# A change to a kernel

A Trainium2 kernel in raw Bass. Each change is traced through the code before it is run; then its result is given, and at the end why.

## The inputs

From the reference program:

~~~python
kernel_name = 'mk_seq_postln_d1_jaxref_r2_e5f0d8'
~~~

The reference program's inputs, by name, type and shape:

~~~text
L0_attn_x: float32 [2, 4096, 512]
L0_attn_h_filter: float32 [4, 512]
L0_attn_g_filter: float32 [4, 512]
L0_attn_h_synth: float32 [4, 512]
L0_attn_g_synth: float32 [4, 512]
L0_attn_norm_gamma: float32 [512]
L0_attn_norm_beta: float32 [512]
L0_ffn_w_gate: int32 [1536, 512]
L0_ffn_w_up: int32 [1536, 512]
L0_ffn_w_down: int32 [512, 1536]
~~~

## The kernel

This version passes the check below. Parts that the changes do not touch are left out, as marked.

~~~python
from contextlib import ExitStack
import concourse.bass as bass
from concourse import mybir
P = 128
BATCHES, SEQ, C = 2, 4096, 512
HID = 1536
NC = C // P
NH = HID // P
TOK = 1024
PER_BATCH = SEQ // TOK
ITERS = BATCHES * PER_BATCH
BLK = 512
SUBS = TOK // P
DSUB = BLK // P
M1 = TOK // 2
M2 = TOK // 4
XW = TOK + 6
LW = M1 + 2
QW = M2 + 3
HEAD = 32
LN_EPS = 1e-5
ATTN_EPS = 1e-6
X1_SCALE = 2048.0
H_SCALE = 0.125
WSCALE = 1.0 / 127.0
PIECES = 12
PW = HID
# ... lines 28 to 30 left out
ALU = mybir.AluOpType
ACT = mybir.ActivationFunctionType
H0, G0, S0, T0 = 0, 4, 8, 12
S12, S01, S23, T12, T01, T23 = 16, 17, 18, 19, 20, 21
NCOEF = 22
NEXT, NOW, ANA = "next iteration", "this iteration", "analysis"
BESIDE = {
# ... lines 38 to 57 left out
    (1, 3): [(NEXT, "synth1a", 3)],
    (1, 5): [(NEXT, "synth1b", 3), (ANA, "band2", 0)],
    (1, 6): [(ANA, "band2", 1)],
    (1, 7): [(NEXT, "norm1", 0), (ANA, "band2", 2)],
    (1, 8): [(NEXT, "norm2", 0), (NEXT, "normq", 0), (NEXT, "norm1", 1), (ANA, "band2", 3), (ANA, "exp", 0)],
    (1, 9): [(NEXT, "normx", 0), (NEXT, "norm2", 1), (NEXT, "normq", 1), (NEXT, "norm1", 2)],
    (1, 10): [(NEXT, "norm3", 0), (NEXT, "normx", 1), (NEXT, "norm2", 2), (NEXT, "normq", 2),
              (NEXT, "norm1", 3), (ANA, "keys", 0)],
    (1, 11): [(NEXT, "norm3", 1), (NEXT, "normx", 2), (NEXT, "norm2", 3), (NEXT, "normq", 3)],
    (1, 12): [(NEXT, "norm3", 2), (NEXT, "normx", 3), (ANA, "turn", 0), (ANA, "turn", 1), (ANA, "turn", 2),
              (ANA, "turn", 3)],
    (1, 13): [(ANA, "kv", 0), (NEXT, "norm3", 3), (ANA, "blocks", 0)],
    (1, 14): [(NEXT, "norm1", 4)],
    (1, 15): [(NEXT, "norm1", 5)],
}
OPEN_A, OPEN_B = [("low1", 0)], [("low1", 1), ("band2", 0), ("band2", 1), ("band2", 2), ("band2", 3), ("exp", 0)]
CLOSE = [("keys", 0), ("turn", 0), ("turn", 1), ("turn", 2), ("turn", 3), ("kv", 0)]
FIRST_MIX = [("high1", 0), ("dens", 0), ("high1", 1), ("attend", 0)]
for _c in range(NC):
    FIRST_MIX += [("synth2", _c)] + ([("attend", _c + 1)] if _c + 1 < NC else []) + \
                 [("synth1a", _c), ("synth1b", _c)]
FIRST_NORM = []
for _s in range(7):
    FIRST_NORM += ([("norm3", _s - 3)] if 0 <= _s - 3 < 4 else []) + ([("normx", _s - 2)] if 0 <= _s - 2 < 4 else []) + \
                  ([("norm2", _s - 1), ("normq", _s - 1)] if 0 <= _s - 1 < 4 else []) + \
                  ([("norm1", _s)] if _s < 6 else [])
N_HIGH1, N_LOW1, N_BAND2, N_SYN2, N_SYN1, N_KEYS, N_BLOCKS = 8, 8, 7, 9, 10, 5, 5
AHEAD = PER_BATCH + 1
HEADS = C // HEAD
def mixer_ffn(nc, x_tok, x_chan, taps, gamma, beta, edge, weights, identity, block_mask, head_mask, head_spread,
              out):
    q_dram = nc.dram_tensor("q_scratch", [P, BATCHES, NC, SEQ // 4 + 3], F32, kind="Internal").ap()
    h2_dram = nc.dram_tensor("h2_scratch", [P, BATCHES, NC, SEQ // 4 + 3], F32, kind="Internal").ap()
    with ExitStack() as ctx:
        def sb(name, shape, dt=F32):
            return ctx.enter_context(nc.sbuf_tensor(name, shape, dt))
        def sem(name):
            return ctx.enter_context(nc.semaphore(name))
        w16 = sb("w16", [P, PIECES * PW], F16)
        coef = sb("coef", [P, NC, NCOEF])
# ... lines 98 to 100 left out
        ident = sb("ident", [P, P])
# ... lines 102 to 105 left out
        xa = sb("xa", [P, NC, XW])
        l1 = sb("l1", [P, NC, LW])
        l2 = sb("l2", [P, NC, M2])
        h2 = sb("h2", [P, NC, M2])
        keys = sb("keys", [P, NC, M2])
# ... lines 111 to 141 left out
        h_f = sb("h_f", [P, 2, BLK])
# ... lines 143 to 145 left out
        ps_gu = [[ctx.enter_context(nc.psum_tensor(f"ps_{n}{k}", [P, BLK], F32)) for n in ("gate", "up")]
                 for k in range(2)]
        ps_d = [ctx.enter_context(nc.psum_tensor(f"ps_down{k}", [P, C], F32)) for k in range(2)]
        ps_x = ctx.enter_context(nc.psum_tensor("ps_x", [P, 512], F32))
        ps_y = ctx.enter_context(nc.psum_tensor("ps_y", [P, 512], F32))
        ld_const, zero_pads = sem("ld_const"), sem("zero_pads")
        ld_w = [sem(f"ld_w{n}") for n in range(3)]
        ld_xa = [sem(f"ld_xa{c}") for c in range(NC)]
        ld_xb, ld_q, ld_h2 = sem("ld_xb"), sem("ld_q"), sem("ld_h2")
        ld_xt = [sem(f"ld_xt{n}") for n in range(4)]
        st_q, st_h2 = sem("st_q"), sem("st_h2")
        st_out = [sem(f"st_out{t}") for t in range(DSUB)]
        set_dve, set_pool, coef_ready, w_cast = sem("set_dve"), sem("set_pool"), sem("coef_ready"), sem("w_cast")
        sums_zero = sem("sums_zero")
        l1_first, band2_first, low1_step, band2_step = (sem("l1_first"), sem("band2_first"), sem("low1_step"),
                                                        sem("band2_step"))
        exp_done, keys_step, turned, turn_out = sem("exp_done"), sem("keys_step"), sem("turned"), sem("turn_out")
        kv_ready, kv_added, blocks_step = sem("kv_ready"), sem("kv_added"), sem("blocks_step")
        h1_first, low_first, high1_step = sem("h1_first"), sem("low_first"), sem("high1_step")
        den_ready, den_step, qk_ready, rden_out, att_done = (sem("den_ready"), sem("den_step"), sem("qk_ready"),
                                                             sem("rden_out"), sem("att_done"))
        syn2_step, syn1_step = sem("syn2_step"), sem("syn1_step")
        s_ready, s_stats, s_mv, s_centred = sem("s_ready"), sem("s_stats"), sem("s_mv"), sem("s_centred")
        var1_eps, rstd1, x_beta = sem("var1_eps"), sem("rstd1"), sem("x_beta")
        r_ready, nmean2, r_squares, var2, rstd2, shift2 = (sem("r_ready"), sem("nmean2"), sem("r_squares"),
                                                           sem("var2"), sem("rstd2"), sem("shift2"))
        x1_ready, x1_turned, x1_hi_ready, x1_lo_ready = (sem("x1_ready"), sem("x1_turned"), sem("x1_hi_ready"),
                                                         sem("x1_lo_ready"))
        gu_ready, silu_done, h_mul, hi_done, lo_done = (sem("gu_ready"), sem("silu_done"), sem("h_mul"),
                                                        sem("hi_done"), sem("lo_done"))
        d_ready, z_done, nmean3, z_squares = sem("d_ready"), sem("z_done"), sem("nmean3"), sem("z_squares")
        var3, rstd3, shift3, out_done = sem("var3"), sem("rstd3"), sem("shift3"), sem("out_done")
        def hold(eng, semaphore, value):
            eng.wait_ge(semaphore, value)
            eng.nop(nofuse=True)
        def before(steps):
            def run(names, index, batch):
                for name, n in names:
                    if name in steps:
                        steps[name](index, batch, n)
            return run
        def first(index):
            return isinstance(index, int) and index == 0
        def iterations(eng, body):
            with eng.Fori(0, 2) as i:
                body(i, 0, True, False)
            body(2, 0, True, True)
            body(3, 0, False, True)
            with eng.Fori(PER_BATCH, ITERS - 1) as i:
                body(i, 1, False, False)
            body(ITERS - 1, 1, False, True)
        def beside(b, k, i, batch, analysis, last, steps):
            for which, name, n in BESIDE.get((b, k), []):
                if name not in steps:
                    continue
                if which is NOW:
                    steps[name](i, batch, n)
                elif which is NEXT and not (last and batch == 1):
                    steps[name](i + 1, batch + (1 if last and not analysis else 0), n)
                elif which is ANA and analysis and (name != "blocks" or last):
                    steps[name](i + AHEAD, 1, n)
        block = ctx.enter_context(nc.Block())
        @block.sync
        def _(sp):
            def load_xa(a, c):
                sp.dma_start(xa[:, c, :], x_chan[:, bass.ds(a, 1), c, :]).then_inc(ld_xa[c], 16)
            def low1(a, batch, p):
                if isinstance(a, int) and a == ITERS - 1:
                    return
                hold(sp, low1_step, (2 * a + p) * N_LOW1 + 6)
                load_xa(a + 1, 2 * p)
                load_xa(a + 1, 2 * p + 1)
            def keys_store(a, batch, _):
                at = (a - PER_BATCH * batch) * M2 + 1
                hold(sp, band2_step, (a + 1) * NC * N_BAND2)
                sp.dma_start(h2_dram[:, batch, :, bass.ds(at, M2)], h2[:, :, :]).then_inc(st_h2, 16)
                hold(sp, keys_step, (a + 1) * N_KEYS)
                sp.dma_start(q_dram[:, batch, :, bass.ds(at, M2)], keys[:, :, :]).then_inc(st_q, 16)
            def load_xb(j):
                sp.dma_start(xb[:, :, :], x_chan[:, bass.ds(j, 1), :, :].rearrange("p a c n -> p (a c) n")
                             ).then_inc(ld_xb, 16)
            def load_bands(j, batch):
                at = (j - PER_BATCH * batch) * M2
                hold(sp, st_q, 16 * PER_BATCH * (batch + 1))
                hold(sp, st_h2, 16 * PER_BATCH * (batch + 1))
                sp.dma_start(q_in[:, :, :], q_dram[:, batch, :, bass.ds(at, QW)]).then_inc(ld_q, 16)
                sp.dma_start(h2_in[:, :, :], h2_dram[:, batch, :, bass.ds(at, QW)]).then_inc(ld_h2, 16)
            def load_xt(j, t):
                sp.dma_start(xt[:, t % 4, :], x_tok[bass.ds(j * TOK + t * P, P), :]).then_inc(ld_xt[t % 4], 16)
            def after_norm2(j, batch, t):
                if isinstance(j, int) and j == ITERS - 1 and t >= 4:
                    return
                hold(sp, r_ready, SUBS * j + t + 1)
                load_xt(j + (t + 4) // SUBS, (t + 4) % SUBS)
            def load_weights(a):
                for n in range(3):
                    if not first(a):
                        hold(sp, w_cast, 3 * a)
                    sp.dma_start(stage[:, n * PW:(n + 1) * PW], weights[:, bass.ds((a * 3 + n) * PW, PW)]
                                 ).then_inc(ld_w[n], 16)
            steps = {"low1": low1, "keys": keys_store, "norm2": after_norm2}
            run = before(steps)
            for c in range(NC):
                load_xa(0, c)
            for dst, src in ((coef[:, :, 0:16], taps), (edge_sb[:, :], edge), (ident[:, :], identity),
                             (mask[:, :], block_mask), (head_of[:, :, :], head_mask),
                             (spread[:, :, :], head_spread), (gamma_b[:, :], gamma), (beta_b[:, :], beta)):
                sp.dma_start(dst, src).then_inc(ld_const, 16)
            hold(sp, set_dve, 1)
            for dram in (q_dram, h2_dram):
                for at, width in ((0, 1), (SEQ // 4 + 1, 2)):
                    sp.dma_start(dram[:, :, :, at:at + width], zeros[:, 0:8 * width].rearrange(
                        "p (b c w) -> p b c w", b=BATCHES, c=NC), allow_slow_non_contiguous=True
                        ).then_inc(zero_pads, 16)
            load_xb(0)
            run(OPEN_A, 0, 0)
            load_weights(0)
            run(OPEN_B, 0, 0)
            def analysis(a):
                run(OPEN_A, a, 0)
                load_weights(a)
                run(CLOSE, a - 1, 0)
                run(OPEN_B, a, 0)
            analysis(1)
            with sp.Fori(2, PER_BATCH) as a:
                analysis(a)
            run(OPEN_A, PER_BATCH, 1)
            run(CLOSE, PER_BATCH - 1, 0)
            hold(sp, zero_pads, 64)
            load_bands(0, 0)
            for t in range(4):
                load_xt(0, t)
            run(OPEN_B + CLOSE, PER_BATCH, 1)
            run(FIRST_NORM, 0, 0)
            def body(i, batch, analysis, last):
                more = not (last and batch == 1)
                for b in range(2):
                    for k in range(NH + DSUB):
                        if (b, k) == (0, 0) and more:
                            hold(sp, syn1_step, N_SYN1 * NC * (i + 1))
                            load_xb(i + 1)
                            load_bands(i + 1, batch + (1 if last and not analysis else 0))
                        beside(b, k, i, batch, analysis, last, steps)
                        if k >= NH:
                            t = k - NH
                            B = 2 * i + b
                            hold(sp, out_done, DSUB * B + t + 1)
                            sp.dma_start(out[bass.ds(B * BLK + t * P, P), :], z[:, t, :]).then_inc(st_out[t], 16)
            iterations(sp, body)
            for t in range(DSUB):
                hold(sp, st_out[t], 16 * (2 * ITERS + 1))
        @block.tensor
        def _(pe):
            def turn(a, batch, c):
# ... lines 300 to 311 left out
                for n, src in enumerate((keys[:, c, 0:P], keys[:, c, P:2 * P], l2[:, c, 0:P], l2[:, c, P:2 * P])):
                    mm = pe.transpose(bank[:, n * P:(n + 1) * P], src, ident[:, :])
                mm.then_inc(turned, 1)
            def kv(a, batch, _):
                pe.wait_ge(turn_out, NC * (a + 1))
                for c in range(NC):
                    for n in range(2):
                        mm = pe.matmul(ps_x[:, c * P:(c + 1) * P], kvt[:, c, n * P:(n + 1) * P],
                                       kvt[:, c, (2 + n) * P:(3 + n) * P], start=(n == 0), stop=(n == 1))
                mm.then_inc(kv_ready, 1)
            def dens(j, batch, _):
                pe.wait_ge(ld_q, 16 * (j + 1))
                pe.wait_ge(blocks_step, N_BLOCKS * (batch + 1))
                if first(j):
                    pe.wait_ge(turn_out, NC * AHEAD)
                else:
                    pe.wait_ge(x1_lo_ready, SUBS * j)
                for c in range(NC):
                    mm = pe.matmul(ps_y[0:HEADS, 0:QW], z_heads[:, c, :], q_in[:, c, :], start=(c == 0),
                                   stop=(c == NC - 1))
                mm.then_inc(den_ready, 1)
            def attend(j, batch, c):
                if c == 0:
                    pe.wait_ge(den_step, 2 * (j + 1))
                    if first(j):
                        pe.wait_ge(kv_added, AHEAD)
                    else:
                        pe.wait_ge(s_centred, SUBS * j)
                else:
                    pe.wait_ge(att_done, NC * j + c)
                pe.matmul(ps_y[:, 0:QW], spread[:, c, :], den[:, :], start=True, stop=True)
                pe.matmul(ps_x[:, 0:QW], kv_blocks[:, c, :], q_in[:, c, :], start=True, stop=True
                          ).then_inc(qk_ready, 1)
            def norm1(j, batch, t):
                if t == 0:
                    pe.wait_ge(syn1_step, N_SYN1 * NC * (j + 1))
                    pe.wait_ge(att_done, NC * (j + 1))
                else:
                    pe.wait_ge(s_centred, SUBS * j + t)
                if t == 4 and batch == 0:
                    pe.wait_ge(kv_added, j + AHEAD)
                for c in range(NC):
                    mm = pe.transpose(ps_x[:, c * P:(c + 1) * P], s_chan[:, c, t * P:(t + 1) * P], ident[:, :])
                mm.then_inc(s_ready, 1)
            def norm3(j, batch, t):
                s = SUBS * j + t
                pe.wait_ge(x1_ready, s + 1)
                if t == 0:
                    pe.wait_ge(att_done, NC * (j + 1))
                else:
                    pe.wait_ge(x1_lo_ready, s)
                if t == 3 and batch == 0:
                    pe.wait_ge(turn_out, NC * (j + AHEAD))
                for c in range(NC):
                    mm = pe.transpose(ps_y[:, c * P:(c + 1) * P], x1[:, t, c * P:(c + 1) * P], ident[:, :])
                mm.then_inc(x1_turned, 1)
            steps = {"turn": turn, "kv": kv, "dens": dens, "attend": attend, "norm1": norm1, "norm3": norm3}
            def gate_up(B, b, k):
                if k == 0:
                    pe.wait_ge(x1_hi_ready, DSUB * (B + 1))
                    pe.wait_ge(x1_lo_ready, DSUB * (B + 1))
                pe.wait_ge(h_mul, NH * B + k + 1)
                for g in range(2):
                    for c in range(NC):
                        w = w16[:, (g * NC + c) * PW + k * P:(g * NC + c) * PW + (k + 1) * P]
                        pe.matmul(ps_gu[k % 2][g][:, :], w, x1_hi[:, b, c, :], start=(c == 0), stop=False)
                        mm = pe.matmul(ps_gu[k % 2][g][:, :], w, x1_lo[:, b, c, :], start=False, stop=(c == NC - 1))
                mm.then_inc(gu_ready, 1)
            def down(B, t):
                pe.wait_ge(z_done, DSUB * B + t + 1)
                for k in range(NH):
                    if t == 0 and k >= NH - 3:
                        pe.wait_ge(hi_done, NH * B + k + 1)
                        pe.wait_ge(lo_done, NH * B + k + 1)
                    elif t == 0 and k == 0:
                        pe.wait_ge(hi_done, NH * B + NH - 3)
                        pe.wait_ge(lo_done, NH * B + NH - 3)
                    w = w16[:, 2 * NC * PW + k * C:2 * NC * PW + (k + 1) * C]
                    pe.matmul(ps_d[t % 2][:, :], h_hi[:, k, t * P:(t + 1) * P], w, start=(k == 0), stop=False)
                    mm = pe.matmul(ps_d[t % 2][:, :], h_lo[:, k, t * P:(t + 1) * P], w, start=False,
                                   stop=(k == NH - 1))
                mm.then_inc(d_ready, 1)
            def body(i, batch, analysis, last):
                for b in range(2):
                    for k in range(NH):
                        gate_up(2 * i + b, b, k)
                        beside(b, k, i, batch, analysis, last, steps)
                    for t in range(DSUB):
                        beside(b, NH + t, i, batch, analysis, last, steps)
                        down(2 * i + b, t)
            pe.wait_ge(ld_const, 128)
            run = before(steps)
            run(CLOSE, 0, 0)
            with pe.Fori(1, PER_BATCH) as a:
                run(CLOSE, a, 0)
            run(CLOSE, PER_BATCH, 1)
            run(FIRST_MIX + FIRST_NORM, 0, 0)
            pe.wait_ge(w_cast, PIECES)
            iterations(pe, body)
        @block.scalar
        def _(act):
            def first_tap(dst, src, c, tap, done):
                nc.scalar.activation(dst, src, ACT.Copy, scale=coef[:, c, tap:tap + 1]).then_inc(done, 1)
            def low1(a, batch, p):
                for c in (2 * p, 2 * p + 1):
                    act.wait_ge(ld_xa[c], 16 * (a + 1))
                    if c == 0 and not first(a):
                        act.wait_ge(band2_step, NC * N_BAND2 * a)
                    first_tap(l1[:, c, :], xa[:, c, 0:2 * LW - 1:2], c, H0, l1_first)
            def band2(a, batch, c):
                act.wait_ge(low1_step, (2 * a + c // 2 + 1) * N_LOW1)
                if c == 0 and not first(a):
                    act.wait_ge(keys_step, N_KEYS * a)
                    act.wait_ge(turned, NC * a)
                    act.wait_ge(st_h2, 16 * a)
                first_tap(l2[:, c, :], l1[:, c, 0:2 * M2 - 1:2], c, H0, band2_first)
                first_tap(h2[:, c, :], l1[:, c, 0:2 * M2 - 1:2], c, G0, band2_first)
            def exp(a, batch, _):
                act.wait_ge(band2_step, NC * N_BAND2 * (a + 1))
                nc.scalar.activation(keys[:, :, :], keys[:, :, :], ACT.Exp).then_inc(exp_done, 1)
            def turn(a, batch, c):
                act.wait_ge(turned, NC * a + c + 1)
                if c == 0:
                    if batch == 1 and not (isinstance(a, int) and a == PER_BATCH):
                        act.wait_ge(syn1_step, N_SYN1 * NC * (a - PER_BATCH + 1))
                    if not first(a):
                        act.wait_ge(kv_ready, a)
                nc.scalar.activation(kvt[:, c, :], (ps_x, ps_y)[c % 2][:, :], ACT.Copy).then_inc(turn_out, 1)
            def high1(j, batch, p):
                if p == 0:
                    act.wait_ge(ld_xb, 16 * (j + 1))
                    if not first(j):
                        act.wait_ge(syn1_step, N_SYN1 * NC * j)
                    if first(j):
                        act.wait_ge(kv_ready, AHEAD)
                    elif batch == 0 or isinstance(j, int):
                        act.wait_ge(kv_ready, j + PER_BATCH)
                for c in (2 * p, 2 * p + 1):
                    first_tap(h1[:, c, :], xb[:, c, 0:2 * LW - 1:2], c, G0, h1_first)
            def synth2(j, batch, c):
                if c == 0:
                    act.wait_ge(ld_h2, 16 * (j + 1))
                if not (isinstance(j, int) and NC * j + c < 2):
                    act.wait_ge(syn1_step, N_SYN1 * (NC * j + c - 1))
                u = M2 + 1
                first_tap(low[:, c % 2, 0:2 * u - 1:2], h2_in[:, c, 0:u], c, T01, low_first)
                first_tap(low[:, c % 2, 1:2 * u:2], h2_in[:, c, 0:u], c, T0, low_first)
            def attend(j, batch, c):
                act.wait_ge(qk_ready, NC * j + c + 1)
                if not (isinstance(j, int) and NC * j + c < 2):
                    act.wait_ge(syn2_step, N_SYN2 * (NC * j + c - 1))
                nc.scalar.activation(att[:, c % 2, :], ps_y[:, 0:QW], ACT.Copy).then_inc(rden_out, 1)
            def normq(j, batch, t):
                act.wait_ge(nmean2, SUBS * j + t + 1)
                nc.scalar.activation(junk[:, :], x1[:, t, :], ACT.Square, bias=rs2[:, t, 1:2],
                                     accum_out=rs2[:, t, 2:3]).then_inc(r_squares, 1)
            def normx(j, batch, t):
                act.wait_ge(shift2, SUBS * j + t + 1)
                act.wait_ge(r_squares, SUBS * j + t + 1)
                nc.scalar.activation(x1[:, t, :], x1[:, t, :], ACT.Identity, bias=rs2[:, t, 5:6],
                                     scale=rs2[:, t, 4:5]).then_inc(x1_ready, 1)
            def norm3(j, batch, t):
                act.wait_ge(x1_turned, SUBS * j + t + 1)
                nc.scalar.activation(x1_hi[:, t // DSUB, :, (t % DSUB) * P:(t % DSUB + 1) * P],
                                     ps_y[:, :].rearrange("p (c n) -> p c n", c=NC), ACT.Copy
                                     ).then_inc(x1_hi_ready, 1)
            early = {"low1": low1, "band2": band2, "high1": high1, "attend": attend, "synth2": synth2,
                     "norm3": norm3}
            late = {"exp": exp, "turn": turn, "normq": normq, "normx": normx}
            def cast_weights(a):
                for n in range(3):
                    act.wait_ge(ld_w[n], 16 * (a + 1))
                    nc.scalar.activation(w16[:, bass.ds((a * 3 + n) * PW, PW)], stage[:, n * PW:(n + 1) * PW],
                                         ACT.Copy).then_inc(w_cast, 1)
            def analysis(a):
                run(OPEN_A, a, 0)
                run(CLOSE, a - 1, 0)
                run(OPEN_B, a, 0)
                cast_weights(a)
            act.wait_ge(coef_ready, 6)
            run = before({**early, **late})
            run(OPEN_A + OPEN_B, 0, 0)
            cast_weights(0)
            analysis(1)
            with act.Fori(2, PER_BATCH) as a:
                analysis(a)
            run(OPEN_A, PER_BATCH, 1)
            run(CLOSE, PER_BATCH - 1, 0)
            run(OPEN_B + CLOSE, PER_BATCH, 1)
            run(FIRST_MIX + FIRST_NORM, 0, 0)
            def normalise(B, t):
                act.wait_ge(shift3, DSUB * B + t + 1)
                nc.scalar.activation(z[:, t, :], z[:, t, :], ACT.Identity, bias=rs3[:, t, 5:6],
                                     scale=rs3[:, t, 4:5]).then_inc(out_done, 1)
            def body(i, batch, analysis, last):
                for b in range(2):
                    B = 2 * i + b
                    for k in range(NH):
                        act.wait_ge(gu_ready, NH * B + k + 1)
                        nc.scalar.activation(gate_s[:, k % 2, :], ps_gu[k % 2][0][:, :], ACT.Silu,
                                             scale=WSCALE / X1_SCALE).then_inc(silu_done, 1)
                        beside(b, k, i, batch, analysis, last, early)
                        act.wait_ge(h_mul, NH * B + k + 3)
                        nc.scalar.activation(h_hi[:, k, :], h_f[:, k % 2, :], ACT.Copy).then_inc(hi_done, 1)
                        beside(b, k, i, batch, analysis, last, late)
                    for t in range(DSUB):
                        beside(b, NH + t, i, batch, analysis, last, early)
                        if t > 0:
                            normalise(B, t - 1)
                        beside(b, NH + t, i, batch, analysis, last, late)
                        act.wait_ge(nmean3, DSUB * B + t + 1)
                        nc.scalar.activation(junk[:, :], z[:, t, :], ACT.Square, bias=rs3[:, t, 1:2],
                                             accum_out=rs3[:, t, 2:3]).then_inc(z_squares, 1)
                    normalise(B, DSUB - 1)
            iterations(act, body)
        @block.gpsimd
        def _(pool):
            nc.gpsimd.memset(minus_half[:], -0.5).then_inc(set_pool, 1)
            nc.gpsimd.memset(eps1[:], LN_EPS).then_inc(set_pool, 1)
            nc.gpsimd.memset(minus_part[:], -1.0 / C).then_inc(set_pool, 1)
            pool.wait_ge(set_pool, 3)
            pool.wait_ge(ld_const, 128)
            def norm1(j, batch, t):
                s = SUBS * j + t
                pool.wait_ge(s_mv, s + 1)
                nc.gpsimd.tensor_tensor(rs1[:, t, 0:1], mv1[:, t, 1:2], eps1[:, :], ALU.add).then_inc(var1_eps, 1)
                pool.wait_ge(var1_eps, s + 1)
                nc.gpsimd.tensor_tensor(rs1[:, t, 1:2], rs1[:, t, 0:1], minus_half[:, :], ALU.pow
                                        ).then_inc(rstd1, 1)
            def xbeta(j, batch, t):
                pool.wait_ge(ld_xt[t % 4], 16 * (2 * j + t // 4 + 1))
                nc.gpsimd.tensor_tensor(xt[:, t % 4, :], xt[:, t % 4, :], beta_b[:, :], ALU.add
                                        ).then_inc(x_beta, 1)
            def norm1_and_x(j, batch, t):
                xbeta(j, batch, t)
                norm1(j, batch, t)
            def norm2(j, batch, t):
                pool.wait_ge(r_ready, SUBS * j + t + 1)
                nc.gpsimd.tensor_tensor(rs2[:, t, 1:2], rs2[:, t, 0:1], minus_part[:, :], ALU.mult
                                        ).then_inc(nmean2, 1)
            def scale_and_shift(rs, n, squares, eps, shrink, var, rstd, shift):
                hold(pool, squares, n)
                nc.gpsimd.tensor_scalar(rs[:, 3:4], rs[:, 2:3], shrink / C, eps * shrink, ALU.mult, ALU.add
                                        ).then_inc(var, 1)
                pool.wait_ge(var, n)
                nc.gpsimd.tensor_tensor(rs[:, 4:5], rs[:, 3:4], minus_half[:, :], ALU.pow).then_inc(rstd, 1)
                pool.wait_ge(rstd, n)
                nc.gpsimd.tensor_tensor(rs[:, 5:6], rs[:, 1:2], rs[:, 4:5], ALU.mult).then_inc(shift, 1)
            def normq(j, batch, t):
                scale_and_shift(rs2[:, t, :], SUBS * j + t + 1, r_squares, LN_EPS, X1_SCALE ** -2,
                                var2, rstd2, shift2)
            steps = {"norm1": norm1_and_x, "norm2": norm2, "normq": normq}
            before(steps)(FIRST_NORM, 0, 0)
            def body(i, batch, analysis, last):
                for b in range(2):
                    for k in range(NH + DSUB):
                        beside(b, k, i, batch, analysis, last, steps)
                        if k >= NH:
                            t = k - NH
                            n = DSUB * (2 * i + b) + t + 1
                            pool.wait_ge(z_done, n + 2)
                            nc.gpsimd.tensor_tensor(rs3[:, t, 1:2], rs3[:, t, 0:1], minus_part[:, :], ALU.mult
                                                    ).then_inc(nmean3, 1)
                            scale_and_shift(rs3[:, t, :], n, z_squares, LN_EPS * X1_SCALE ** 2, 1.0,
                                            var3, rstd3, shift3)
            iterations(pool, body)
        @block.vector
        def _(dve):
            V = nc.vector
            V.memset(zeros[:], 0.0).then_inc(set_dve, 1)
            V.memset(kv_sum[:], 0.0).then_inc(h_mul, 2)
            V.memset(z_sum[:], 0.0).then_inc(z_done, 2)
            dve.wait_ge(ld_const, 128)
            for dst, a, b in ((S12, S0 + 1, S0 + 2), (S01, S0, S0 + 1), (S23, S0 + 2, S0 + 3),
                              (T12, T0 + 1, T0 + 2), (T01, T0, T0 + 1), (T23, T0 + 2, T0 + 3)):
                V.tensor_tensor(coef[:, :, dst:dst + 1], coef[:, :, a:a + 1], coef[:, :, b:b + 1], ALU.add
                                ).then_inc(coef_ready, 1)
            dve.wait_ge(coef_ready, 6)
            for t in range(DSUB):
                V.memset(z[:, t, 0:1], 0.0).then_inc(st_out[t], 16)
            def tap(acc, src, c, n, add=None):
                return V.scalar_tensor_tensor(out=acc, in0=src, scalar=coef[:, c, n:n + 1],
                                              in1=acc if add is None else add, op0=ALU.mult, op1=ALU.add)
            def edges(band, j):
                return V.tensor_tensor(band[:, 0:LW:LW - 1], band[:, 0:LW:LW - 1],
                                       edge_sb[:, bass.ds(2 * j, 2)], ALU.mult)
            def pair_taps(dst, src, p, g, j, first_done, step, base):
                for k in range(1, 4):
                    for u in range(2):
                        c = 2 * p + u
                        if k == 1:
                            dve.wait_ge(first_done, NC * j + c + 1)
                        else:
                            dve.wait_ge(step, base + 2 * (k - 2) + u + 1)
                        tap(dst[:, c, :], src[:, c, k:k + 2 * LW - 1:2], c, g + k).then_inc(step, 1)
                for u in range(2):
                    dve.wait_ge(step, base + 5 + u)
                    edges(dst[:, 2 * p + u, :], j).then_inc(step, 1)
            def low1(a, batch, p):
                pair_taps(l1, xa, p, H0, a, l1_first, low1_step, (2 * a + p) * N_LOW1)
            def band2(a, batch, c):
                n = (NC * a + c) * N_BAND2
                dve.wait_ge(low1_step, (2 * a + c // 2 + 1) * N_LOW1)
                dve.wait_ge(band2_first, 2 * (NC * a + c + 1))
                for k in range(1, 4):
                    for which, (band, g) in enumerate(((l2, H0), (h2, G0))):
                        if k > 1:
                            dve.wait_ge(band2_step, n + 2 * (k - 1) + which - 1)
                        tap(band[:, c, :], l1[:, c, k:k + 2 * M2 - 1:2], c, g + k).then_inc(band2_step, 1)
                dve.wait_ge(band2_step, n + 5)
                if c == 0 and not first(a):
                    dve.wait_ge(turned, NC * a)
                    dve.wait_ge(st_q, 16 * a)
                V.tensor_scalar(keys[:, c, :], l2[:, c, :], 0.0, None, ALU.min).then_inc(band2_step, 1)
            def keys_sum(a, batch, _):
                dve.wait_ge(exp_done, a + 1)
                for c in range(NC):
                    V.scalar_tensor_tensor(out=keys[:, c, :], in0=l2[:, c, :], scalar=0.0, in1=keys[:, c, :],
                                           op0=ALU.max, op1=ALU.add, accum_out=z_part[:, c:c + 1]
                                           ).then_inc(keys_step, 1)
                dve.wait_ge(keys_step, N_KEYS * a + NC)
                V.tensor_tensor(z_sum[:, :], z_sum[:, :], z_part[:, :], ALU.add).then_inc(keys_step, 1)
            def kv(a, batch, _):
                dve.wait_ge(kv_ready, a + 1)
                V.tensor_tensor(kv_sum[:, :], ps_x[:, :], kv_sum[:, :], ALU.add).then_inc(kv_added, 1)
            def blocks(a, batch, _):
                dve.wait_ge(kv_added, PER_BATCH * (batch + 1))
                V.tensor_tensor(kv_blocks[:, :, :], kv_sum[:, :].rearrange("p (c n) -> p c n", c=NC),
                                mask[:, None, :].to_broadcast([P, NC, P]), ALU.mult).then_inc(blocks_step, 1)
                dve.wait_ge(keys_step, N_KEYS * PER_BATCH * (batch + 1))
                for c in range(NC):
                    V.tensor_scalar(z_heads[:, c, :], head_of[:, c, :], z_sum[:, c:c + 1], None, ALU.mult
                                    ).then_inc(blocks_step, 1)
            def high1(j, batch, p):
                pair_taps(h1, xb, p, G0, j, h1_first, high1_step, (2 * j + p) * N_HIGH1)
            def dens(j, batch, _):
                dve.wait_ge(den_ready, j + 1)
                V.tensor_scalar(den[:, :], ps_y[0:HEADS, 0:QW], ATTN_EPS, None, ALU.add).then_inc(den_step, 1)
                dve.wait_ge(den_step, 2 * j + 1)
                V.reciprocal(den[:, :], den[:, :]).then_inc(den_step, 1)
            def attend(j, batch, c):
                dve.wait_ge(rden_out, NC * j + c + 1)
                V.tensor_tensor(att[:, c % 2, :], ps_x[:, 0:QW], att[:, c % 2, :], ALU.mult).then_inc(att_done, 1)
            def synth2(j, batch, c):
                n = (NC * j + c) * N_SYN2
# ... lines 657 to 675 left out
                dve.wait_ge(syn2_step, n + 8)
                edges(low[:, c % 2, :], j).then_inc(syn2_step, 1)
            def synth1a(j, batch, c):
                n = (NC * j + c) * N_SYN1
# ... lines 680 to 706 left out
            def aggregate(dst, src, stats, value):
                hold(dve, stats, value)
                return V.bn_aggr(dst, src)
            def norm1(j, batch, t):
                s = SUBS * j + t
                dve.wait_ge(s_ready, s + 1)
                V.bn_stats(st1[:, t, :], ps_x[:, :]).then_inc(s_stats, 1)
                aggregate(mv1[:, t, :], st1[:, t, :], s_stats, s + 1).then_inc(s_mv, 1)
                dve.wait_ge(s_mv, s + 1)
                V.scalar_tensor_tensor(out=x1[:, t, :], in0=ps_x[:, :], scalar=mv1[:, t, 0:1],
                                       in1=gamma_b[:, :], op0=ALU.subtract, op1=ALU.mult).then_inc(s_centred, 1)
            def norm2(j, batch, t):
                s = SUBS * j + t
                dve.wait_ge(s_centred, s + 1)
                dve.wait_ge(x_beta, s + 1)
                dve.wait_ge(rstd1, s + 1)
                V.scalar_tensor_tensor(out=x1[:, t, :], in0=x1[:, t, :], scalar=rs1[:, t, 1:2],
                                       in1=xt[:, t % 4, :], op0=ALU.mult, op1=ALU.add,
                                       accum_out=rs2[:, t, 0:1]).then_inc(r_ready, 1)
            def norm3(j, batch, t):
                dve.wait_ge(x1_hi_ready, SUBS * j + t + 1)
                cols = slice((t % DSUB) * P, (t % DSUB + 1) * P)
                V.tensor_tensor(x1_lo[:, t // DSUB, :, cols], ps_y[:, :].rearrange("p (c n) -> p c n", c=NC),
                                x1_hi[:, t // DSUB, :, cols], ALU.subtract).then_inc(x1_lo_ready, 1)
            steps = {"low1": low1, "band2": band2, "keys": keys_sum, "kv": kv, "blocks": blocks, "high1": high1,
                     "dens": dens, "attend": attend, "synth2": synth2, "synth1a": synth1a, "synth1b": synth1b,
                     "norm1": norm1, "norm2": norm2, "norm3": norm3}
            run = before(steps)
            def analysis(a):
                run(OPEN_A, a, 0)
                run(CLOSE, a - 1, 0)
                run(OPEN_B, a, 0)
            run(OPEN_A + OPEN_B, 0, 0)
            analysis(1)
            with dve.Fori(2, PER_BATCH) as a:
                analysis(a)
            run(OPEN_A, PER_BATCH, 1)
            run(CLOSE, PER_BATCH - 1, 0)
            blocks(PER_BATCH - 1, 0, 0)
            dve.wait_ge(blocks_step, N_BLOCKS)
            V.memset(kv_sum[:], 0.0).then_inc(sums_zero, 1)
            V.memset(z_sum[:], 0.0).then_inc(sums_zero, 1)
            dve.wait_ge(sums_zero, 2)
            run(OPEN_B + CLOSE, PER_BATCH, 1)
            run(FIRST_MIX + FIRST_NORM, 0, 0)
            def body(i, batch, analysis, last):
                for b in range(2):
                    B = 2 * i + b
                    for k in range(NH):
                        n = NH * B + k
                        dve.wait_ge(silu_done, n + 1)
                        V.scalar_tensor_tensor(out=h_f[:, k % 2, :], in0=ps_gu[k % 2][1][:, :],
                                               scalar=WSCALE * H_SCALE / X1_SCALE, in1=gate_s[:, k % 2, :],
                                               op0=ALU.mult, op1=ALU.mult).then_inc(h_mul, 1)
                        beside(b, k, i, batch, analysis, last, steps)
                        dve.wait_ge(hi_done, n + 1)
                        V.tensor_tensor(h_lo[:, k, :], h_f[:, k % 2, :], h_hi[:, k, :], ALU.subtract
                                        ).then_inc(lo_done, 1)
                    for t in range(DSUB):
                        n = DSUB * B + t
                        beside(b, NH + t, i, batch, analysis, last, steps)
                        dve.wait_ge(d_ready, n + 1)
                        dve.wait_ge(st_out[t], 16 * (B + 1))
                        V.scalar_tensor_tensor(out=z[:, t, :], in0=ps_d[t % 2][:, :],
                                               scalar=WSCALE * X1_SCALE / H_SCALE, in1=x1[:, b * DSUB + t, :],
                                               op0=ALU.mult, op1=ALU.add, accum_out=rs3[:, t, 0:1]
                                               ).then_inc(z_done, 1)
            iterations(dve, body)
def kernel(L0_attn_x, L0_attn_h_filter, L0_attn_g_filter, L0_attn_h_synth, L0_attn_g_synth,
# ... lines 776 to 804 left out
    for name, a in (("x_tok", x.reshape(BATCHES * SEQ, C)), ("x_chan", x_chan), ("taps", taps), ("gamma", gamma), ("beta", beta),
# ... lines 806 to 808 left out
        args.append(nc.dram_tensor(name, a.shape, mybir.dt.from_np(a.dtype), kind="ExternalInput").ap())
    out = nc.dram_tensor("out", (BATCHES * SEQ, C), F32, kind="ExternalOutput").ap()
# ... lines 811 to 814 left out
~~~

## The check

Each version is built for the chip and then run in the instruction-level simulator with its race detector on. The run must end, and the outputs must be finite and agree with the reference within bounds. A version can fail by a data race, a semaphore race, a deadlock, NaN or inf, wrong values, a read of memory that it has not written, or a refusal by the build. The simulator fills memory that was never written with NaN and refuses most reads of bytes that still belong to an earlier tile.

## Change 1, to the kernel above

~~~diff
--- before.py
+++ after.py
@@ -70,8 +70,11 @@
     (1, 14): [(NEXT, "norm1", 4)],
     (1, 15): [(NEXT, "norm1", 5)],
 }
-OPEN_A, OPEN_B = [("low1", 0)], [("low1", 1), ("band2", 0), ("band2", 1), ("band2", 2), ("band2", 3), ("exp", 0)]
+OPEN_A = [("low1", 0), ("conv1", 0)]
 CLOSE = [("keys", 0), ("turn", 0), ("turn", 1), ("turn", 2), ("turn", 3), ("kv", 0)]
+OPEN_B = [("low1", 1), ("band2", 0), ("band2", 1), ("conv2", 2), ("conv2", 3), ("cast", 0)]
+KV_ADD = [("kv_add", 0)]
+OPEN_C = [("band2", 2), ("band2", 3), ("exp", 0)]
 FIRST_MIX = [("high1", 0), ("dens", 0), ("high1", 1), ("attend", 0)]
 for _c in range(NC):
     FIRST_MIX += [("synth2", _c)] + ([("attend", _c + 1)] if _c + 1 < NC else []) + \
@@ -161,6 +164,7 @@
                                                         sem("band2_step"))
         exp_done, keys_step, turned, turn_out = sem("exp_done"), sem("keys_step"), sem("turned"), sem("turn_out")
         kv_ready, kv_added, blocks_step = sem("kv_ready"), sem("kv_added"), sem("blocks_step")
+        diag_ready, conv1_ready, conv2_ready = sem("diag_ready"), sem("conv1_ready"), sem("conv2_ready")
         h1_first, low_first, high1_step = sem("h1_first"), sem("low_first"), sem("high1_step")
         den_ready, den_step, qk_ready, rden_out, att_done = (sem("den_ready"), sem("den_step"), sem("qk_ready"),
                                                              sem("rden_out"), sem("att_done"))
@@ -184,6 +188,8 @@
                     if name in steps:
                         steps[name](index, batch, n)
             return run
+        def diag(n):
+            return z[:, n // 4, (n % 4) * P:(n % 4 + 1) * P]
         def first(index):
             return isinstance(index, int) and index == 0
         def iterations(eng, body):
@@ -260,12 +266,12 @@
             load_xb(0)
             run(OPEN_A, 0, 0)
             load_weights(0)
-            run(OPEN_B, 0, 0)
+            run(OPEN_B + OPEN_C, 0, 0)
             def analysis(a):
                 run(OPEN_A, a, 0)
                 load_weights(a)
                 run(CLOSE, a - 1, 0)
-                run(OPEN_B, a, 0)
+                run(OPEN_B + OPEN_C, a, 0)
             analysis(1)
             with sp.Fori(2, PER_BATCH) as a:
                 analysis(a)
@@ -275,7 +281,7 @@
             load_bands(0, 0)
             for t in range(4):
                 load_xt(0, t)
-            run(OPEN_B + CLOSE, PER_BATCH, 1)
+            run(OPEN_B + OPEN_C + CLOSE, PER_BATCH, 1)
             run(FIRST_NORM, 0, 0)
             def body(i, batch, analysis, last):
                 more = not (last and batch == 1)
@@ -399,11 +405,35 @@
                     for t in range(DSUB):
                         beside(b, NH + t, i, batch, analysis, last, steps)
                         down(2 * i + b, t)
+            def conv1(a, batch, _):
+                half = LW // 2
+                for c in (2, 3):
+                    pe.wait_ge(ld_xa[c], 16 * (a + 1))
+                    for n in range(2):
+                        for k in range(4):
+                            at = 2 * n * half + k
+                            mm = pe.matmul(ps_gu[c - 2][n][:, 0:half], diag(8 * (c - 2) + k),
+                                           xa[:, c, at:at + 2 * half - 1:2], start=(k == 0), stop=(k == 3))
+                    mm.then_inc(conv1_ready, 1)
+            def conv2(a, batch, c):
+                pe.wait_ge(low1_step, (2 * a + 2) * N_LOW1)
+                for g in range(2):
+                    for k in range(4):
+                        mm = pe.matmul(ps_d[c - 2][:, g * M2:(g + 1) * M2], diag(8 * (c - 2) + 4 * g + k),
+                                       l1[:, c, k:k + 2 * M2 - 1:2], start=(k == 0), stop=(k == 3))
+                mm.then_inc(conv2_ready, 1)
+            def analysis(a, batch=0):
+                run(OPEN_A, a, batch)
+                run(CLOSE, a - 1, 0)
+                run(OPEN_B, a, batch)
             pe.wait_ge(ld_const, 128)
-            run = before(steps)
-            run(CLOSE, 0, 0)
-            with pe.Fori(1, PER_BATCH) as a:
-                run(CLOSE, a, 0)
+            pe.wait_ge(diag_ready, 16)
+            run = before({**steps, "conv1": conv1, "conv2": conv2})
+            run(OPEN_A + OPEN_B, 0, 0)
+            analysis(1)
+            with pe.Fori(2, PER_BATCH) as a:
+                analysis(a)
+            analysis(PER_BATCH, 1)
             run(CLOSE, PER_BATCH, 1)
             run(FIRST_MIX + FIRST_NORM, 0, 0)
             pe.wait_ge(w_cast, PIECES)
@@ -478,26 +508,43 @@
             early = {"low1": low1, "band2": band2, "high1": high1, "attend": attend, "synth2": synth2,
                      "norm3": norm3}
             late = {"exp": exp, "turn": turn, "normq": normq, "normx": normx}
-            def cast_weights(a):
+            def low1_out(a, batch, p):
+                if p == 0:
+                    low1(a, batch, p)
+                    return
+                half = LW // 2
+                for c in (2, 3):
+                    act.wait_ge(conv1_ready, 2 * a + c - 1)
+                    nc.scalar.activation(l1[:, c, 0:half], ps_gu[c - 2][0][:, 0:half], ACT.Copy)
+                    nc.scalar.activation(l1[:, c, half:LW], ps_gu[c - 2][1][:, 0:half], ACT.Copy
+                                         ).then_inc(l1_first, 1)
+            def band2_out(a, batch, c):
+                if c < 2:
+                    band2(a, batch, c)
+                    return
+                act.wait_ge(conv2_ready, 2 * a + c - 1)
+                for g, band in enumerate((l2, h2)):
+                    nc.scalar.activation(band[:, c, :], ps_d[c - 2][:, g * M2:(g + 1) * M2], ACT.Copy
+                                         ).then_inc(band2_first, 1)
+            def cast_weights(a, batch, _):
+                if isinstance(a, int) and a == PER_BATCH:
+                    return
                 for n in range(3):
                     act.wait_ge(ld_w[n], 16 * (a + 1))
                     nc.scalar.activation(w16[:, bass.ds((a * 3 + n) * PW, PW)], stage[:, n * PW:(n + 1) * PW],
                                          ACT.Copy).then_inc(w_cast, 1)
-            def analysis(a):
-                run(OPEN_A, a, 0)
+            def analysis(a, batch=0):
+                run(OPEN_A, a, batch)
                 run(CLOSE, a - 1, 0)
-                run(OPEN_B, a, 0)
-                cast_weights(a)
+                run(OPEN_B + OPEN_C, a, batch)
             act.wait_ge(coef_ready, 6)
-            run = before({**early, **late})
-            run(OPEN_A + OPEN_B, 0, 0)
-            cast_weights(0)
+            run = before({**early, **late, "low1": low1_out, "band2": band2_out, "cast": cast_weights})
+            run(OPEN_A + OPEN_B + OPEN_C, 0, 0)
             analysis(1)
             with act.Fori(2, PER_BATCH) as a:
                 analysis(a)
-            run(OPEN_A, PER_BATCH, 1)
-            run(CLOSE, PER_BATCH - 1, 0)
-            run(OPEN_B + CLOSE, PER_BATCH, 1)
+            analysis(PER_BATCH, 1)
+            run(CLOSE, PER_BATCH, 1)
             run(FIRST_MIX + FIRST_NORM, 0, 0)
             def normalise(B, t):
                 act.wait_ge(shift3, DSUB * B + t + 1)
@@ -531,6 +578,10 @@
             nc.gpsimd.memset(minus_part[:], -1.0 / C).then_inc(set_pool, 1)
             pool.wait_ge(set_pool, 3)
             pool.wait_ge(ld_const, 128)
+            for n in range(16):
+                c = 2 + n // 8
+                nc.gpsimd.tensor_tensor(diag(n), ident[:, :], coef[:, c, n % 8:n % 8 + 1].to_broadcast([P, P]), ALU.mult
+                                        ).then_inc(diag_ready, 1)
             def norm1(j, batch, t):
                 s = SUBS * j + t
                 pool.wait_ge(s_mv, s + 1)
@@ -588,7 +639,7 @@
                                 ).then_inc(coef_ready, 1)
             dve.wait_ge(coef_ready, 6)
             for t in range(DSUB):
-                V.memset(z[:, t, 0:1], 0.0).then_inc(st_out[t], 16)
+                V.memset(h_f[:, 0, t:t + 1], 0.0).then_inc(st_out[t], 16)
             def tap(acc, src, c, n, add=None):
                 return V.scalar_tensor_tensor(out=acc, in0=src, scalar=coef[:, c, n:n + 1],
                                               in1=acc if add is None else add, op0=ALU.mult, op1=ALU.add)
@@ -731,23 +782,39 @@
             steps = {"low1": low1, "band2": band2, "keys": keys_sum, "kv": kv, "blocks": blocks, "high1": high1,
                      "dens": dens, "attend": attend, "synth2": synth2, "synth1a": synth1a, "synth1b": synth1b,
                      "norm1": norm1, "norm2": norm2, "norm3": norm3}
-            run = before(steps)
-            def analysis(a):
-                run(OPEN_A, a, 0)
+            def low1_edges(a, batch, p):
+                if p == 0:
+                    low1(a, batch, p)
+                    return
+                for c in (2, 3):
+                    dve.wait_ge(l1_first, NC * a + c + 1)
+                    edges(l1[:, c, :], a).then_inc(low1_step, N_LOW1 // 2)
+            def band2_min(a, batch, c):
+                if c < 2:
+                    band2(a, batch, c)
+                    return
+                dve.wait_ge(band2_first, 2 * (NC * a + c + 1))
+                V.tensor_scalar(keys[:, c, :], l2[:, c, :], 0.0, None, ALU.min).then_inc(band2_step, N_BAND2)
+            run = before({**{name: steps[name] for name in steps if name != "kv"}, "low1": low1_edges,
+                          "band2": band2_min, "kv_add": kv})
+            def analysis(a, batch=0):
+                run(OPEN_A, a, batch)
                 run(CLOSE, a - 1, 0)
-                run(OPEN_B, a, 0)
-            run(OPEN_A + OPEN_B, 0, 0)
+                run(OPEN_B, a, batch)
+                run(KV_ADD, a - 1, 0)
+            run(OPEN_A + OPEN_B + OPEN_C, 0, 0)
             analysis(1)
+            run(OPEN_C, 1, 0)
             with dve.Fori(2, PER_BATCH) as a:
                 analysis(a)
-            run(OPEN_A, PER_BATCH, 1)
-            run(CLOSE, PER_BATCH - 1, 0)
+                run(OPEN_C, a, 0)
+            analysis(PER_BATCH, 1)
             blocks(PER_BATCH - 1, 0, 0)
             dve.wait_ge(blocks_step, N_BLOCKS)
             V.memset(kv_sum[:], 0.0).then_inc(sums_zero, 1)
             V.memset(z_sum[:], 0.0).then_inc(sums_zero, 1)
             dve.wait_ge(sums_zero, 2)
-            run(OPEN_B + CLOSE, PER_BATCH, 1)
+            run(OPEN_C + CLOSE + KV_ADD, PER_BATCH, 1)
             run(FIRST_MIX + FIRST_NORM, 0, 0)
             def body(i, batch, analysis, last):
                 for b in range(2):
~~~

### Trace

1. Hunks in order.
   - The lists are split into `OPEN_A`, `OPEN_B`, `KV_ADD`, `OPEN_C`. Semaphores `diag_ready`, `conv1_ready`, `conv2_ready` are new, and `diag(n)` is a view of `z`.
   - Sync runs `OPEN_B + OPEN_C`.
   - TensorE gains `conv1` (`xa` into the four `ps_gu` banks) and `conv2` (`l1` into `ps_d`).
   - ScalarE gains `low1_out`, `band2_out` and `cast` as a step.
   - GpSimd builds 16 diagonals.
   - VectorE moves the `st_out` memsets to `h_f`, gains `low1_edges` and `band2_min`, and defers the kv sum.

2. Diagonals. `diag(n)` covers `z[:, 0..3, 0..512)`, 16 blocks of 128. GpSimd writes them after `pool.wait_ge(ld_const, 128)` (eight DMAs of 16), from `ident` and `coef[:, c, n % 8]`. VectorE writes only `coef` columns 16 to 21 meanwhile. All operands are SBUF, so GpSimd may use them. TensorE waits for `diag_ready` 16. The old memset of `z` would have collided and is now on `h_f[:, 0, t:t+1]`, whose next printed writer is VectorE in the body. Storage declarations of `z` and `stage` are in left-out lines, so aliasing cannot be judged.

3. Shapes and values. `half` = 514 // 2 = 257, inside a bank of 512 fp32. The largest slice starts at 514 + 3 = 517 and ends at 517 + 513 = 1030 = `XW`. For `conv2` the last column is 3 + 510 = 513, inside `LW`. A diagonal is its own transpose, so `lhsT.T @ rhs` scales each channel. `8 * (c - 2) + k` picks H taps 0 to 3, and `+ 4 * g` picks G taps 4 to 7. The matches are right.

4. Do the two groups in one `ps_d` bank damage each other? Group g=0 runs its four matmuls before g=1 starts. The PSUM page of the Trainium skill says the first matmul clears bits over the bank, not data, so the finished half stays.

5. `low1_step` counts. For p=0 `pair_taps` gives 16a+1 to 16a+8. For p=1 the two edges add 4 each: 16a+12, 16a+16. Sync holds for (2a+1)*8+6 = 16a+14, met only at 16a+16. By then `edges` has waited for `l1_first` 4a+4, so ScalarE has read both channels' banks and TensorE has finished with `xa`. The next load of `xa[:, 2..3]` is safe. `conv1(a+1)` waits for that load, so its overwrite of `ps_gu` follows the readers too.

6. `low1_out` has a first `activation` without an increment. Could VectorE's `edges` read column 0 before it lands? The increment belongs to the following activation on the same engine. The skill calls ScalarE's queue strict FIFO, and a count such as `l1_first` 4a+3 already rests on earlier ScalarE instructions having completed. The second activation reads neither output of the first. This ordering looks sound, though it is the narrowest one.

7. `l1_first` gets 2 for p=0 and 2 for p=1, four per step. `band2_first` gets 2 per channel, 8 per step. `band2_step` gets 7 per channel, 28 per step. At a=5 the steady code therefore starts from `l1_first` 20, `band2_first` 40, `band2_step` 140, as its waits need. `conv1_ready` and `conv2_ready` gain two per step; waits are 2a+1 and 2a+2.

8. Reuse of `l1[:, 2..3]`. At a+1 ScalarE first runs `low1` p=0 with `band2_step` 28(a+1). The last 7 come from `band2_min` c=3, after `band2_first`, after `conv2_ready` 2a+2. TensorE has then finished reading `l1`. Reuse of `ps_d`: `conv2(a)` waits for `low1_step` 16a+16, behind `low1_out(a, 1)`, behind `band2_out(a-1, 3)` on ScalarE. It is closed.

9. Reuse of `l2`, `h2`, `keys`. The c==0 calls keep waits for `keys_step`, `turned`, `st_h2` on ScalarE and `turned`, `st_q` on VectorE. Channels 2 and 3 follow on the same engines. `keys_store` waits for `band2_step` 28(a+1), which includes both ScalarE outputs of c=3 through `band2_first` 8a+8.

10. Does the new order form a cycle? At a=0, `conv1` gives `low1_out`, then `edges`, `conv2`, `band2_out`, `band2_min`, `exp`. At a=1 VectorE does low1 p=0, then `keys_sum(0)`, which needs the earlier `exp(0)`. TensorE does `conv1(1)`, turn and kv for 0, then `conv2(1)`. VectorE's edges for 1 do not need the kv sum, and `KV_ADD(0)` finds `kv_ready` 1. The printed part of `turn` leaves out its waits. Any need for the previous kv sum precedes `keys(a)` on VectorE, since `KV_ADD(a-1)` is already done. A middle a=3 runs the same, with `OPEN_C(3)` inside the loop.

11. Weights. Sync's `load_weights(a)` waits for `w_cast` 3a. ScalarE's `cast(a-1)` now comes before its `band2` 2 and 3, so it is earlier than before. `cast(a)` needs the load issued after sync's `OPEN_A(a)`, which needs `low1_step` 16a+6 only. The a=4 call returns, leaving 12 = `PIECES`.

12. The batch boundary. `analysis(4, 1)` on VectorE ends with `KV_ADD(3)`, so `kv_added` is 4. `blocks(3)` then reads the sums, with `keys_step` 20 reached. The zeroing follows. Only later does `CLOSE(4)` add into `z_sum` and `KV_ADD(4)` into `kv_sum`, giving `kv_added` 5 = `AHEAD`. TensorE's `conv2(4)` waits for `low1_step` 80, issued before `blocks`. ScalarE's `exp(4)` waits for 140, which `OPEN_C(4)` supplies. Nothing loops back.

13. Hand-over to the feed-forward part. `gate_up(0)` waits for `x1_hi_ready`, produced by ScalarE after `low1_out(4)` and `band2_out(4)`, so `ps_gu` and `ps_d` are free. VectorE first writes `z` after `d_ready` 1, which follows every diagonal read on TensorE. `conv1` for c=3 uses different banks from those ScalarE reads for c=2, and likewise `conv2`, so no collision arises.

14. The riskiest new access is `edges` reading the half of `l1` written by the activation without an increment. `dve.wait_ge(l1_first, NC * a + c + 1)` closes it through ScalarE's order. Next is the reuse of `ps_gu`, closed by sync's `low1_step` hold at 16a+14. Hidden storage aliasing and hidden `turn` waits remain as small doubt. The forecast is that the version passes.

Verdict before the run: it passes the check (chance of passing: 80 in 100).

### Result

The version passed the check.

## Why change 1 passed

A near version failed with a data race:

~~~text
RaceCondition: Single-core race (core 0)
WRITE(z) without proper synchronization with prior op WRITE(z) which is Pool instruction #9, but this WRITE is only synchronized with Pool instructions through #4.
Prior Instruction I-6923 :  PL TensorTensor wait:S[ld_const]>=128 out=[dt.float32@z_set:[[2048, 128], [1, 128]]] in=[dt.float32@ident_set:[[128, 128], [1, 128]], dt.float32@coef_set+44:[[88, 128], [0, 128]]] op=AluOpType.mult  update:S[diag_ready]++1
Current Instruction I-8070 : DVE Memset out=[dt.float32@z_set:[[2048, 128], [1, 1]]] mode=Const constant=0  update:S[st_out0]+=16
~~~

From that version to this one:

~~~diff
--- before.py
+++ after.py
@@ -640,5 +640,5 @@
             dve.wait_ge(coef_ready, 6)
             for t in range(DSUB):
-                V.memset(z[:, t, 0:1], 0.0).then_inc(st_out[t], 16)
+                V.memset(h_f[:, 0, t:t + 1], 0.0).then_inc(st_out[t], 16)
             def tap(acc, src, c, n, add=None):
                 return V.scalar_tensor_tensor(out=acc, in0=src, scalar=coef[:, c, n:n + 1],
~~~

The place where it could most easily have broken is the new use of `z`. `diag(n)` returns a view of `z`, and GpSimd fills 16 such blocks after `pool.wait_ge(ld_const, 128)`. VectorE seeds `st_out[t]` after waiting for `ld_const` 128 and its own `coef_ready` 6. Neither wait covers `diag_ready`.

In the near version the seed was `V.memset(z[:, t, 0:1], 0.0)`. The message names this pair. I-6923 is GpSimd's first diagonal: it writes 128 columns from the start of `z`, and `coef_set+44` is channel group 2, column 0. I-8070 writes the first element of the same rows and increments `st_out0`. Before change 1 that memset was safe, because no printed GpSimd instruction wrote `z`.

The passing version seeds through `V.memset(h_f[:, 0, t:t + 1], 0.0)`. The next printed writer of `h_f` is VectorE itself. The first VectorE write of `z` waits for `d_ready` 1, which TensorE raises after every convolution, and TensorE had waited for `diag_ready` 16.

The rule is that two engines' writes to the same bytes need proper synchronization with the earlier one, such as a wait on it, direct or through another engine. The message states it, and the overview page of the Trainium skill calls unsynchronised access a real hazard. The near version on a chip is not run.

The trace in hindsight. The forecast was right. Step 2 decided it: it saw that the old memset of `z` "would have collided" with the diagonals and that it now targets `h_f`. Step 13 closed the later writes with `d_ready` 1. Recounting gives 257, 1030, 16a+14, 28(a+1), 80 and 140, as the trace has them.

Step 2 left aliasing of `z` and `stage` open, and step 10 left the waits of `turn` open because those lines are not printed. The pass settles both for the simulator. It also settles there the half of `l1` in step 6 whose `activation` has no increment.

To carry over. When a change lends an idle buffer to a new writer on another engine, list every existing write to that buffer, including setup memsets that exist only to raise a semaphore, and find the wait that orders each against the new writer.
